# A change to a kernel

A Trainium2 kernel in Tile for eight cores. Each change is traced through the code before it is run; then its result is given, and at the end why.

## The inputs

From the reference program:

~~~python
kernel_name = 'mk_conv_seq_d2_conv_nchw128_r2_251faa'
~~~

The reference program's inputs, by name, type and shape, before any split over the cores:

~~~text
x: bfloat16 [8, 64, 64, 64]
L0_conv_k_td: bfloat16 [9, 64, 64]
L0_conv_k_dt: bfloat16 [9, 64, 64]
L0_conv_k_lr: bfloat16 [9, 64, 64]
L0_conv_k_rl: bfloat16 [9, 64, 64]
L1_conv_w_fc1: bfloat16 [16, 64]
L1_conv_ln1_w: bfloat16 [16]
L1_conv_ln1_b: bfloat16 [16]
L1_conv_w_fc2: bfloat16 [1600, 16]
L1_conv_ln2_w: bfloat16 [64]
L1_conv_ln2_b: bfloat16 [64]
L1_conv_w_expand: bfloat16 [256, 64]
L1_conv_w_shrink: bfloat16 [64, 256]
L1_conv_grn_gamma: bfloat16 [256]
L1_conv_grn_beta: bfloat16 [256]
~~~

## The kernel

This version passes the check below.

~~~python
import contextlib
from concourse import bass, mybir
from concourse.libnrt import PhysicalAddress, get_dma_mask_from_physical, logical_to_physical_core_id
from concourse.masks import make_identity
F32 = mybir.dt.float32
BF = mybir.dt.bfloat16
ALU = mybir.AluOpType
ACT = mybir.ActivationFunctionType
AX = mybir.AxisListType
CHUNKS = [(256 * j, 256) for j in range(8)]
ORDER = """
A.0.0.0 A.0.0.1 A.0.0.2 A.0.1.0 A.0.1.1 A.0.1.2 Bz.0 A.1.0.0 A.1.0.1 A.1.0.2 A.1.1.0 A.1.1.1 A.1.1.2 Bs.0 Cz.0 Cs.0 u2.0
ve.0 A.2.0.0 Bz.1 A.2.0.1 mx.0 A.2.0.2 pw.0 A.2.1.0 Bs.1 Cz.1 A.2.1.1 Cs.1 A.2.1.2 D.0 u2.1 A.3.0.0 Bz.2 ve.1 A.3.0.1
zn.0 mx.1 A.3.0.2 pw.1 A.3.1.0 A.3.1.1 Cz.2 A.3.1.2 Bz.3 Bs.2 Cs.2 u2.2 ve.2 E.0.0 E.0.1 D.1 GE.0.0 mx.2 GE.0.1 A.4.0.0
A.4.0.1 Cz.3 A.4.0.2 Bs.3 zn.1 Cs.3 A.4.1.0 Sd.0.0.2 A.4.1.1 u2.3 pw.2 Sp.0.1.3 A.4.1.2 E.1.0 ve.3 Sa.0.0.2 Sd.0.1.3
Bz.4 Bs.4 D.2 E.1.1 Cz.4 Cs.4 H.2 GE.1.0 zn.2 mx.3 Sr.0.1.3 u2.4 pw.3 E.2.0 ve.4 GE.1.1 D.3 mx.4 Sd.1.0.0 zn.3 pw.4
E.2.1 GE.2.0 Sp.2.0.5 D.4 E.3.0 H.2 GE.2.1 E.3.1 GE.3.0 GE.3.1 Sd.1.1.0 zn.4 E.4.0 GE.4.0 Sd.2.1.0 E.4.1 H.6 Sp.3.1.5 GE.4.1
Sr.2.0.5 Sd.4.0.0 Sd.3.0.2 Sr.3.1.5 Sa.3.0.2 Sa.4.1.1
"""
def input_shard_spec():
    return {"x": (("core_a", "core_b", "hbm"), None, None, None)}
def route(src_rank, arm):
    base = arm.logical - arm.logical % 8
    s = logical_to_physical_core_id(base + src_rank, arm.node_id_4, trn_type="TRN2")
    d = logical_to_physical_core_id(base, arm.node_id_4, trn_type="TRN2")
    return get_dma_mask_from_physical(s, d), PhysicalAddress.from_phys(d, node_id=arm.node_id_4)
def kernel(tc, ins, outs):
    nc = tc.nc
    ins = {k: v[tuple(slice(None) for _ in v.shape)] for k, v in ins.items()}
    out = outs[0][tuple(slice(None) for _ in range(4))]
    x = ins["x"]
    xf = x.rearrange("b c h w -> (b c) (h w)")
    with tc.sbuf_pool(name="main", bufs=1) as P, contextlib.ExitStack() as scope:
        O = P.tile([128, 2048], BF, name="O")
        every = P.tile([128, 7 * 2048], BF, name="every")
        raw = P.tile([128, 4096], BF, name="raw")
        Y = P.tile([128, 64, 36], BF, name="Y")
        Z = P.tile([128, 68, 36], BF, name="Z")
        R = P.tile([128, 32, 64], BF, name="R")
        Q = P.tile([128, 2, 34, 36], BF, name="Q")
        W = {}
        kn = ["L0_conv_k_td", "L0_conv_k_dt", "L0_conv_k_lr", "L0_conv_k_rl"]
        for n in kn:
            W[n] = P.tile([128, 5, 128], BF, name="W" + n)
        def load_w(n, e0, e1):
            k = ins[n].rearrange("t i o -> i t o")
            w = W[n][:].rearrange("p d (e o) -> p (d e) o", e=2)
            e0.dma_start(out=w[0:64, 0:9, :], in_=k)
            e1.dma_start(out=w[64:128, 1:10, :], in_=k)
        def load_x(h0, h1, e0, e1):
            e0.dma_start(out=raw[64:128, h0 * 64:h1 * 64], in_=xf[:, h0 * 64:h1 * 64])
            e1.dma_start(out=raw[0:64, h0 * 64:h1 * 64 - 1], in_=xf[:, h0 * 64 + 1:h1 * 64])
        eps = P.tile([128, 1], F32, name="eps")
        warm = P.tile([128, 1], BF, name="warm")
        w0 = W[kn[0]][:].rearrange("p d (e o) -> p (d e) o", e=2)
        nc.sync.dma_start(out=w0[0:64, 0:9, :], in_=ins[kn[0]].rearrange("t i o -> i t o"))
        load_x(0, 8, nc.scalar, nc.sync)
        pre = P.tile([128, 128], BF, name="pre")
        nc.vector.memset(pre[:], 0.0)
        nc.vector.memset(eps[:], 1e-6)
        for n in kn:
            nc.vector.memset(W[n][0:64, 4, 64:128], 0.0)
            nc.vector.memset(W[n][64:128, 0, 0:64], 0.0)
        nc.vector.memset(Y[:, :, 0:2], 0.0)
        nc.vector.memset(Y[:, :, 34:36], 0.0)
        RB = P.tile([128, 4, 36], BF, name="RB")
        nc.vector.memset(RB[:], 0.0)
        load_x(8, 64, nc.sync, nc.scalar)
        nc.scalar.activation(warm[:], eps[:], ACT.Sqrt)
        nc.gpsimd.memset(Z[:, 2:66, 0:2], 0.0)
        nc.gpsimd.memset(Z[:, 2:66, 34:36], 0.0)
        nc.gpsimd.memset(Z[:, 0:2, :], 0.0)
        nc.gpsimd.memset(Z[:, 66:68, :], 0.0)
        nc.gpsimd.memset(Q[:, :, 0, :], 0.0)
        nc.gpsimd.memset(Q[:, :, 33, :], 0.0)
        fc1 = P.tile([128, 128], BF, name="fc1")
        fst = P.tile([125, 13, 16], BF, name="fst")
        ln1 = P.tile([128, 2], BF, name="ln1")
        ln2 = P.tile([128, 2], BF, name="ln2")
        wex = P.tile([128, 2, 64], BF, name="wex")
        wsh = P.tile([128, 256], BF, name="wsh")
        for t in (fc1, ln1, ln2, wsh):
            nc.gpsimd.memset(t[:], 0.0)
        grn = P.tile([128, 2, 2], BF, name="grn")
        load_w(kn[1], nc.sync, nc.sync)
        f2 = ins["L1_conv_w_fc2"]
        nc.sync.dma_start(out=fst[:, 0:12, :], in_=f2[0:1500].rearrange("(i p) r -> p i r", p=125))
        nc.sync.dma_start(out=fst[0:100, 12, :], in_=f2[1500:1600])
        nc.sync.dma_start(out=wex[:], in_=ins["L1_conv_w_expand"].rearrange("(g p) c -> p g c", p=128))
        nc.sync.dma_start(out=wsh[0:64, :], in_=ins["L1_conv_w_shrink"])
        for p in range(2):
            nc.sync.dma_start(out=fc1[0:16, 64 * p:64 * p + 64], in_=ins["L1_conv_w_fc1"])
        for i, n in enumerate(["L1_conv_ln1_w", "L1_conv_ln1_b"]):
            nc.sync.dma_start(out=ln1[0:16, i:i + 1], in_=ins[n].rearrange("(c a) -> c a", a=1))
        for i, n in enumerate(["L1_conv_ln2_w", "L1_conv_ln2_b"]):
            nc.sync.dma_start(out=ln2[0:64, i:i + 1], in_=ins[n].rearrange("(c a) -> c a", a=1))
        for i, n in enumerate(["L1_conv_grn_gamma", "L1_conv_grn_beta"]):
            nc.sync.dma_start(out=grn[:, i, :], in_=ins[n].rearrange("(g c) -> c g", g=2))
        for n in kn[2:]:
            load_w(n, nc.sync, nc.sync)
        ident = P.tile([128, 128], BF, name="ident")
        m32 = P.tile([128, 32], BF, name="m32")
        c16 = P.tile([128, 16], BF, name="c16")
        rep = P.tile([128, 128], BF, name="rep")
        selq = P.tile([128, 4], BF, name="selq")
        bmask = P.tile([128, 128], BF, name="bmask")
        b0m = P.tile([128, 128], BF, name="b0m")
        b1m = P.tile([128, 128], BF, name="b1m")
        ones = P.tile([128, 128], F32, name="ones")
        mhalf = P.tile([128, 8], F32, name="mhalf")
        phalf = P.tile([128, 2], F32, name="phalf")
        f1c = P.tile([128, 128], F32, name="f1c")
        lnr = P.tile([128, 2], F32, name="lnr")
        fcr = P.tile([125, 13, 128], BF, name="fcr")
        Tp = P.tile([128, 64, 7, 7], BF, name="Tp")
        F = P.tile([128, 2, 3, 3, 128], BF, name="F")
        ln2f = P.tile([64, 1], F32, name="ln2f")
        mh = P.tile([128, 2, 128], BF, name="mh")
        weS = P.tile([128, 256], BF, name="weS")
        weT = P.tile([128, 256], BF, name="weT")
        weZ = P.tile([128, 2, 2, 256], BF, name="weZ")
        wsT = P.tile([128, 2, 128], BF, name="wsT")
        be = P.tile([128, 2], F32, name="be")
        bs = P.tile([128, 1], F32, name="bs")
        gam = P.tile([128, 2], F32, name="gam")
        wsg = P.tile([128, 2, 64], BF, name="wsg")
        mean4 = P.tile([128, 128], BF, name="mean4")
        onesb = P.tile([128, 128], BF, name="onesb")
        half = P.tile([128, 1], F32, name="half")
        colsum = P.tile([128, 65], F32, name="colsum")
        psum01 = P.tile([128, 1], F32, name="psum01")
        make_identity(nc, ident[:])
        nc.gpsimd.tensor_add(m32[:], ident[:, 0:32], ident[:, 32:64])
        nc.gpsimd.tensor_add(m32[:], m32[:], ident[:, 64:96])
        nc.gpsimd.tensor_add(m32[:], m32[:], ident[:, 96:128])
        nc.gpsimd.memset(c16[:], 0.0)
        nc.gpsimd.tensor_scalar(c16[0:16, :], ident[0:16, 0:16], -1.0 / 16, 1.0 / 4096, ALU.add, ALU.mult)
        for t, v in ((selq, 0.0), (bmask, 0.0), (rep, 0.0), (mh, 0.0), (weS, 0.0), (weT, 0.0), (ones, 1.0 / 64), (mean4, 1.0 / 256), (onesb, 1.0 / 64), (half, 0.5e-6), (mhalf, -0.5), (phalf, 0.5), (f1c, 0.0), (fcr, 0.0), (Tp, 0.0), (F, 0.0), (weZ, 0.0)):
            nc.gpsimd.memset(t[:], v)
        for k in range(4):
            s = slice(32 * k, 32 * k + 32)
            nc.gpsimd.memset(selq[s, k:k + 1], 1.0 / 64)
            nc.gpsimd.memset(bmask[s, s], 1.0)
            nc.gpsimd.tensor_copy(rep[0:16, 32 * k:32 * k + 16], ident[0:16, 0:16])
        for h in range(2):
            nc.gpsimd.tensor_scalar(
                mh[0:64, h, :].rearrange("p (k c) -> p k c", c=32),
                ident[0:64, 32 * h:32 * h + 32].rearrange("p (k c) -> p k c", k=1).to_broadcast([64, 4, 32]), -1.0 / 64, None, ALU.add)
        def prep(PP):
            for k in range(4):
                nc.gpsimd.tensor_copy(fcr[:, 0:12, 32 * k:32 * k + 16], fst[:, 0:12, :])
                nc.gpsimd.tensor_copy(fcr[0:100, 12, 32 * k:32 * k + 16], fst[0:100, 12, :])
                yield
            t1 = PP.tile([128, 512], F32, name="t1", tag="t")
            nc.tensor.matmul(t1[:, 0:16], fc1[:], c16[:], start=True, stop=True)
            for k in range(4):
                nc.scalar.copy(f1c[:, 32 * k:32 * k + 16], t1[:, 0:16])
            yield
            t1b = PP.tile([128, 512], F32, name="t1b", tag="t")
            nc.tensor.matmul(t1b[:, 0:2], rep[:], ln1[:], start=True, stop=True)
            nc.scalar.copy(lnr[:], t1b[:, 0:2])
            yield
            nc.gpsimd.tensor_scalar(b0m[:], bmask[:], lnr[:, 0:1], None, ALU.mult)
            nc.gpsimd.tensor_scalar(b1m[:], bmask[:], lnr[:, 1:2], None, ALU.mult)
            yield
            for k in range(4):
                tt = PP.tile([128, 512], F32, name="tt", tag="t")
                blocks = range(4 * k, min(4 * k + 4, 13))
                for j in blocks:
                    rows = 125 if j < 12 else 100
                    nc.tensor.matmul(tt[:, 125 * (j - 4 * k):125 * (j - 4 * k) + rows], fcr[0:rows, j, :], ident[0:rows, 0:rows], start=True, stop=True)
                    yield
                nch = 20 if k < 3 else 4
                nc.scalar.copy(Tp[:, 20 * k:20 * k + nch, 1:6, 1:6], tt[:, 0:25 * nch].rearrange("p (c a b) -> p c a b", a=5, b=5))
                yield
            t2 = PP.tile([128, 512], F32, name="t2", tag="t")
            nc.tensor.matmul(t2[:, 0:128], wex[:].rearrange("p g c -> p (g c)"), ident[:], start=True, stop=True)
            for g in range(2):
                nc.scalar.copy(weT[0:64, 128 * g:128 * g + 128], t2[64 * g:64 * g + 64, 0:128])
            yield
            for g in range(2):
                t3 = PP.tile([128, 512], F32, name="t3", tag="t")
                nc.tensor.matmul(t3[:, 0:64], wsh[:, 128 * g:128 * g + 128], ident[:, 0:64], start=True, stop=True)
                nc.scalar.copy(wsT[:, g, 0:64], t3[:, 0:64])
                nc.scalar.copy(wsT[:, g, 64:128], t3[:, 0:64])
                yield
            nc.scalar.copy(ln2f[:], ln2[0:64, 0:1])
            nc.scalar.mul(weS[0:64, :], weT[0:64, :], ln2f[:])
            t4 = PP.tile([128, 512], F32, name="t4", tag="t")
            for g in range(2):
                nc.tensor.matmul(t4[:, g:g + 1], weT[:, 128 * g:128 * g + 128], ln2[:, 1:2], start=True, stop=True)
            nc.scalar.copy(be[:], t4[:, 0:2])
            nc.gpsimd.tensor_copy(gam[:], grn[:, 0, :])
            for g in range(2):
                nc.scalar.mul(wsg[:, g, :], wsT[:, g, 0:64], gam[:, g:g + 1])
            yield
            t5 = PP.tile([128, 512], F32, name="t5", tag="t")
            for g in range(2):
                nc.tensor.matmul(t5[:, 0:1], wsT[:, g, :], grn[:, 1, g:g + 1], start=(g == 0), stop=(g == 1))
            nc.scalar.copy(bs[:], t5[:, 0:1])
            yield
            for h in range(2):
                t6 = PP.tile([128, 512], F32, name="t6", tag="t")
                for g in range(2):
                    nc.tensor.matmul(t6[:, 128 * g:128 * g + 128], mh[:, h, :], weS[:, 128 * g:128 * g + 128], start=True, stop=True)
                    yield
                for k in range(4):
                    s = slice(32 * k, 32 * k + 32)
                    nc.scalar.copy(weZ[s, k & 1, h, :], t6[s, 0:256])
                    yield
            for k in range(4):
                ph, pw = k >> 1, k & 1
                s = slice(32 * k, 32 * k + 32)
                for dw in range(3):
                    for ow in range(2):
                        b = 2 * (dw - 1) + pw - ow + 2
                        if not 0 <= b <= 4:
                            continue
                        for h in range(2):
                            eng = nc.gpsimd.tensor_copy if h else nc.scalar.copy
                            for oh in range(2):
                                a = 2 * (0 - 1) + ph - oh + 2
                                eng(F[s, h, dw, :, 64 * oh + 32 * ow:64 * oh + 32 * ow + 32],
                                    Tp[s, 32 * h:32 * h + 32, a + 1:a + 6:2, b + 1].rearrange("p c d -> p d c"))
                        yield
        hsq = P.tile([128, 1], BF, name="hsq")
        hv = P.tile([128, 1], F32, name="hv")
        L0 = P.tile([128, 128], BF, name="L0")
        L1 = P.tile([128, 128], BF, name="L1")
        epv = P.tile([128, 1], F32, name="epv")
        wc = P.tile([128, 2, 3, 3, 128], BF, name="wc")
        G = P.tile([128, 2, 64, 64], BF, name="G")
        ss = P.tile([128, 2, 10], F32, name="ss")
        nc.gpsimd.memset(ss[:], 0.0)
        with tc.psum_pool(name="pv", bufs=1) as PV:
            hp = PV.tile([128, 16], F32, name="hp", tag="v")
            wps = PV.tile([128, 512], F32, name="wps", tag="rp")
            def junk():
                nc.tensor.matmul(wps[:], W[kn[3]][:, 2, :], Z[:, 10:26, 2:34], start=True, stop=True)
            for i in range(7):
                nc.tensor.matmul(wps[:], pre[:], pre[:].rearrange("p (a f) -> p a f", a=1).to_broadcast([128, 4, 128]), start=True, stop=True)
            with tc.psum_pool(name="pscan", bufs=4) as PS, tc.psum_pool(name="pprep", bufs=2) as PP, tc.sbuf_pool(name="kscan", bufs=2) as KS:
                def conv(ps, n, row, start, stop):
                    for i, d in enumerate(range(5)):
                        nc.tensor.matmul(ps[:], W[n][:, d, :], row[:, d:d + 32], start=(start and i == 0), stop=(stop and i == 4))
                def keep(n, r, reps=10):
                    nc.tensor.matmul(wps[:, 0:32 * reps], W[n][:, 2, :], r[:, 2:34].rearrange("p (a m) -> p a m", a=1).to_broadcast([128, reps, 32]), start=True, stop=True)
                def ahead(n, old, alone=False):
                    ps = PS.tile([128, 32], F32, name="ps")
                    conv(ps, n, old, True, alone)
                    return ps
                count = [0]
                def relu(ps, acc=None):
                    r = RB[:, count[0] % 4, :]
                    count[0] += 1
                    if acc is None:
                        nc.vector.tensor_scalar(r[:, 2:34], ps[:], 0.0, None, ALU.max)
                    else:
                        nc.vector.tensor_scalar(r[:, 2:34], ps[:], 0.0, None, ALU.max, ALU.add, accum_out=acc)
                    return r
                todo = prep(PP)
                with tc.manual_schedule(engines={mybir.EngineType.DVE}):
                    for s0, s1 in ((0, 9),):
                        nc.vector.tensor_copy(w0[64:128, s0 + 1:s1 + 1, :], w0[0:64, s0:s1, :])
                    for pw in range(2):
                        nc.vector.tensor_copy(Y[64 * (1 - pw):64 * (1 - pw) + 64, 0, 2:34], raw[64:128, pw:64:2])
                for h0, h1 in [(8 * i, 8 * i + 8) for i in range(2, 8)]:
                    nc.scalar.copy(Y[:, h0:h1, 2:34], raw[:, 64 * h0:64 * h1:2].rearrange("p (h m) -> p h m", m=32))
                for h in range(16):
                    if h:
                        nc.vector.scalar_tensor_tensor(out=Y[:, h, 2:34], in0=ps[:], scalar=0.0, in1=raw[:, 64 * h:64 * h + 64:2], op0=ALU.max, op1=ALU.add)
                    ps = ahead(kn[0], Y[:, h, :], True)
                    keep(kn[0], Y[:, h, :], 12)
                for h in range(16, 64):
                    n = kn[0] if h < 63 else kn[1]
                    r = relu(ps)
                    ps = ahead(n, Y[:, h, :])
                    conv(ps, n, r, False, True)
                    keep(n, r)
                    nc.vector.tensor_add(Y[:, h, 2:34], Y[:, h, 2:34], r[:, 2:34])
                    if h >= 36:
                        next(todo, None)
                def rephase(h, r):
                    q, m = h & 1, h >> 1
                    for pw in range(2):
                        src = slice(64 * (1 - pw), 64 * (1 - pw) + 64)
                        dst = Z[64 * (1 - q):64 * (1 - q) + 64, 2 + pw:66:2, 2 + m]
                        if r is None:
                            nc.scalar.copy(dst, Y[src, h, 2:34])
                        else:
                            nc.vector.tensor_add(dst, Y[src, h, 2:34], r[src, 2:34])
                rephase(63, None)
                for h in range(62, 0, -1):
                    r = relu(ps)
                    ps = ahead(kn[1], Y[:, h, :])
                    conv(ps, kn[1], r, False, True)
                    keep(kn[1], r)
                    rephase(h, r)
                for pw in range(2):
                    src = slice(64 * (1 - pw), 64 * (1 - pw) + 64)
                    nc.vector.scalar_tensor_tensor(out=Z[64:128, 2 + pw:66:2, 2], in0=ps[src, :], scalar=0.0, in1=Y[src, 0, 2:34], op0=ALU.max, op1=ALU.add)
                cc = scope.enter_context(tc.collective(replica_groups=[list(range(8))], shared_outs=[every[:]], sems=len(CHUNKS)))
                ps = ahead(kn[2], Z[:, 2, :], True)
                keep(kn[2], Z[:, 2, :])
                for w in range(1, 64):
                    n = kn[2] if w < 63 else kn[3]
                    r = relu(ps)
                    ps = ahead(n, Z[:, 2 + w, :])
                    conv(ps, n, r, False, True)
                    keep(n, r)
                    nc.vector.tensor_add(Z[:, 2 + w, 2:34], Z[:, 2 + w, 2:34], r[:, 2:34])
                    next(todo, None)
                for _ in todo:
                    pass
                Rv = R[:].rearrange("p (m e) w -> p e m w", e=2)
                def column(w):
                    if w >= 2:
                        j = KS.tile([128, 32], BF, name="j")
                        nc.scalar.activation(j[:], Z[:, 2 + w, 2:34], ACT.Copy, accum_out=colsum[:, w:w + 1])
                    for b in range(2):
                        for q in range(2):
                            hf = 1 - q
                            dst = Rv[64 * b:64 * b + 64, q, :, w]
                            src = Z[64 * hf:64 * hf + 64, 2 + w, 2 + 16 * b:18 + 16 * b]
                            if b == hf:
                                nc.scalar.copy(dst, src)
                            else:
                                nc.gpsimd.tensor_copy(dst, src)
                j = KS.tile([128, 32], BF, name="j")
                nc.scalar.activation(j[:], Z[:, 3, 2:34], ACT.Copy, accum_out=colsum[:, 64:65])
                column(63)
                ms = scope.enter_context(contextlib.ExitStack())
                for w in range(62, -1, -1):
                    if w == 1:
                        ms.enter_context(tc.manual_schedule(engines={mybir.EngineType.PE, mybir.EngineType.Activation, mybir.EngineType.DVE, mybir.EngineType.Pool}))
                    col = Z[:, 2 + w, 2:34]
                    if w:
                        r = relu(ps, colsum[:, 1:2] if w == 1 else None)
                        ps = ahead(kn[3], Z[:, 2 + w, :])
                        conv(ps, kn[3], r, False, True)
                        keep(kn[3], r)
                        if w == 1:
                            nc.vector.tensor_reduce(out=psum01[:], in_=colsum[:, 1:65], axis=AX.X, op=ALU.add)
                        nc.vector.tensor_add(col, col, r[:, 2:34])
                    else:
                        nc.vector.scalar_tensor_tensor(out=col, in0=ps[:], scalar=0.0, in1=col, op0=ALU.max, op1=ALU.add, accum_out=colsum[:, 0:1])
                    if w >= 1:
                        column(w)
                    if w % 16 == 0:
                        for kb in range(4):
                            ph, pw = kb >> 1, kb & 1
                            for h in range(2):
                                s0 = 64 * (1 - ph) + 32 * h
                                nc.sync.dma_start(out=Q[32 * kb:32 * kb + 32, h, 1 + w // 2:9 + w // 2, :], in_=Z[s0:s0 + 32, 2 + w + pw:18 + w:2, :])
            for i, c in enumerate((psum01[:], colsum[:, 0:1])):
                nc.tensor.matmul(hp[:, 0:1], f1c[:], c, start=(i == 0), stop=(i == 1))
            with tc.psum_pool(name="pz", bufs=2) as PZ, tc.psum_pool(name="pe", bufs=2) as PE_, tc.sbuf_pool(name="wk", bufs=4) as K:
                vp = PZ.tile([128, 2, 256], F32, name="z")
                junk()
                nc.scalar.activation(hsq[:], hp[:, 0:1], ACT.Square)
                nc.vector.tensor_scalar(L0[:], b0m[:], hp[:, 0:1], None, ALU.mult)
                nc.tensor.matmul(vp[:, 0, 0:1], onesb[:], hsq[:], start=True, stop=True)
                junk()
                nc.scalar.activation(hv[:], vp[:, 0, 0:1], ACT.Sqrt, bias=eps[:])
                nc.scalar.activation(warm[:], be[:, 0:1], ACT.Gelu)
                nc.vector.scalar_tensor_tensor(out=L1[:], in0=b1m[:], scalar=hv[:], in1=L0[:], op0=ALU.mult, op1=ALU.add)
                parts = [(24, 8), (16, 8), (8, 8), (4, 4), (0, 4)]
                T = [{} for _ in parts]
                def A(k, h, dw):
                    q, nw = parts[k]
                    n = 32 * nw
                    t = T[k]
                    if (h, dw) == (0, 0):
                        t["z"] = PZ.tile([128, 2, 256], F32, name="z")
                    for dh in range(3):
                        nc.tensor.matmul(t["z"][:, h, 0:n].rearrange("p (w m) -> p w m", m=32), wc[:, h, dw, dh, :],
                                         Q[:, h, q + dw:q + dw + nw, 1 + dh:33 + dh], start=(dw == 0 and dh == 0), stop=(dw == 2 and dh == 2))
                def Bz(k):
                    n = 32 * parts[k][1]
                    t = T[k]
                    t["zc"] = K.tile([128, 2, 256], BF, name="zc")
                    nc.scalar.copy(t["zc"][:, :, 0:n], t["z"][:, :, 0:n])
                def Bs(k):
                    n = 32 * parts[k][1]
                    t = T[k]
                    t["sq"] = K.tile([128, 2, 256], BF, name="sq")
                    zc = t["zc"][:, :, 0:n]
                    nc.vector.tensor_mul(t["sq"][:, :, 0:n], zc, zc)
                def stat(k, i, d):
                    v = T[k]["v"]
                    for b in range(parts[k][1] // 4):
                        for h in range(2):
                            nc.tensor.matmul(v[:, i, 4 * b:4 * b + 4], d[:, h, 128 * b:128 * b + 128], selq[:], start=(h == 0), stop=(h == 1))
                def Cz(k):
                    T[k]["v"] = PV.tile([128, 2, 8], F32, name="v", tag="v")
                    stat(k, 1, T[k]["zc"])
                def Cs(k):
                    stat(k, 0, T[k]["sq"])
                def u2(k):
                    t = T[k]
                    t["u2"] = K.tile([128, 8], F32, name="u2")
                    m = parts[k][1]
                    nc.scalar.activation(t["u2"][:, 0:m], t["v"][:, 1, 0:m], ACT.Square)
                def ve(k):
                    t = T[k]
                    t["ve"] = K.tile([128, 8], F32, name="ve")
                    m = parts[k][1]
                    nc.vector.scalar_tensor_tensor(out=t["ve"][:, 0:m], in0=t["v"][:, 0, 0:m], scalar=1.0, in1=t["u2"][:, 0:m], op0=ALU.mult, op1=ALU.subtract)
                def mx(k):
                    t = T[k]
                    m = parts[k][1]
                    nc.gpsimd.tensor_scalar(t["ve"][:, 0:m], t["ve"][:, 0:m], 0.0, epv[:], ALU.max, ALU.add)
                def pw(k):
                    t = T[k]
                    m = parts[k][1]
                    t["rs"] = K.tile([128, 8], BF, name="rs")
                    nc.gpsimd.tensor_tensor(t["rs"][:, 0:m], t["ve"][:, 0:m], mhalf[:, 0:m], ALU.pow)
                def D(k):
                    t = T[k]
                    n = 32 * parts[k][1]
                    rs = t["rs"]
                    rp = PV.tile([128, 256], F32, name="rp", tag="rp")
                    for b in range(n // 128):
                        for j in range(4):
                            nc.tensor.matmul(rp[32 * j:32 * j + 32, 128 * b:128 * b + 128], rs[:, 4 * b + j:4 * b + j + 1].to_broadcast([128, 32]), ident[:], start=True, stop=True)
                    t["rp"] = rp
                def zn(k):
                    t = T[k]
                    n = 32 * parts[k][1]
                    rp = t["rp"]
                    t["zn"] = K.tile([128, 2, 256], BF, name="zn")
                    nc.vector.tensor_mul(t["zn"][:, :, 0:n], rp[:, 0:n].rearrange("p (h f) -> p h f", h=1).to_broadcast([128, 2, n]), t["zc"][:, :, 0:n])
                def E(k, g):
                    t = T[k]
                    nw = parts[k][1]
                    n = 32 * nw
                    t[g] = PE_.tile([128, 2, 512], F32, name="e", tag="e")
                    ev = t[g][:, :, 0:2 * n].rearrange("p h (m w e) -> p h e w m", e=2, w=nw)
                    for pw in range(2):
                        for h in range(2):
                            for ph in range(2):
                                s = slice(64 * ph, 64 * ph + 64)
                                nc.tensor.matmul(ev[:, ph, pw], weZ[s, pw, h, 128 * g:128 * g + 128], t["zn"][s, h, 0:n], start=(h == 0), stop=(h == 1))
                def ws(k):
                    q, nw = parts[k]
                    return slice(2 * q, 2 * q + 2 * nw)
                def GE(k, g):
                    nw = parts[k][1]
                    gv = G[:, g, :, ws(k)].rearrange("p (m e) w -> p e m w", e=2)
                    nc.scalar.activation(gv, T[k][g][:, :, 0:64 * nw].rearrange("p e (m w) -> p e m w", w=2 * nw), ACT.Gelu, bias=be[:, g:g + 1])
                def sums(k, g, m):
                    n = 2 * parts[k][1]
                    first = {0: "d", 1: "a", 2: "d", 3: "d", 4: "a", 5: "p"}[m]
                    if m in (0, 1, 5):
                        todo = [(first, slice(0, 64), k)]
                    else:
                        todo = [(first, slice(0, 32), k), ({2: "a", 3: "p", 4: "p"}[m], slice(32, 64), 5 + k)]
                    return n, {e: (hs, ss[:, g, j:j + 1]) for e, hs, j in todo}
                def Sd(k, g, m):
                    n, w = sums(k, g, m)
                    hs, acc = w["d"]
                    gw = G[:, g, hs, ws(k)]
                    jk = K.tile([128, 64, 16], BF, name="jkd")
                    nc.vector.tensor_tensor_reduce(out=jk[:, hs, 0:n], in0=gw, in1=gw, scale=1.0, scalar=0.0, op0=ALU.mult, op1=ALU.add, accum_out=acc)
                def Sa(k, g, m):
                    n, w = sums(k, g, m)
                    hs, acc = w["a"]
                    jk = K.tile([128, 64, 16], BF, name="jka")
                    nc.scalar.activation(jk[:, hs, 0:n], G[:, g, hs, ws(k)], ACT.Square, accum_out=acc)
                def Sp(k, g, m):
                    n, w = sums(k, g, m)
                    hs, acc = w["p"]
                    c = hs.stop - hs.start
                    T[k]["p", g] = K.tile([128, 1024], BF, name="jkp")
                    gw = G[:, g, hs, ws(k)]
                    nc.gpsimd.tensor_mul(T[k]["p", g][:, 0:c * n].rearrange("p (h w) -> p h w", w=n), gw, gw)
                def Sr(k, g, m):
                    n, w = sums(k, g, m)
                    hs, acc = w["p"]
                    c = (hs.stop - hs.start) * n
                    jk = K.tile([128, 1024], BF, name="jkr")
                    nc.vector.tensor_scalar(jk[:, 0:c], T[k]["p", g][:, 0:c], 1.0, None, ALU.mult, ALU.add, accum_out=acc)
                def H(k):
                    if "h" not in T[0]:
                        T[0]["h"] = PZ.tile([128, 2, 256], F32, name="z")
                    for i in range(k):
                        nc.tensor.matmul(T[0]["h"][:, 0, :], W[kn[3]][:, 2, :], Z[:, 2:10, 2:34], start=True, stop=True)
                kc = K.tile([128, 6, 384], BF, name="kc")
                kps = [None] * 6
                def kp(i):
                    if i in (0, 1, 3):
                        t = PE_.tile([128, 2, 512], F32, name="kp", tag="e")[:, 0, :]
                    elif i == 2:
                        t = PZ.tile([128, 2, 256], F32, name="z")[:].rearrange("p a b -> p (a b)")
                    else:
                        t = PV.tile([128, 512], F32, name="kps", tag=("rp", "v")[i - 4])[:]
                    kps[i] = t[:, 0:384]
                    nc.tensor.matmul(kps[i], L1[:], F[:, i // 3, i % 3].rearrange("p a b -> p (a b)"), start=True, stop=True)
                def mask(i, eng, src):
                    eng.tensor_mul(wc[:, i // 3, i % 3].rearrange("p a (k c) -> p (a k) c", c=32),
                                   src.rearrange("p (k c) -> p k c", c=32),
                                   m32[:].rearrange("p (k c) -> p k c", k=1).to_broadcast([128, 12, 32]))
                def direct(i):
                    mask(i, nc.vector, kps[i])
                def staged(i, eng):
                    nc.scalar.copy(kc[:, i, :], kps[i])
                    mask(i, eng, kc[:, i, :])
                kp(0)
                direct(0)
                kp(1)
                direct(1)
                kp(2)
                kp(4)
                kp(5)
                staged(2, nc.vector)
                staged(4, nc.gpsimd)
                kp(3)
                direct(3)
                staged(5, nc.vector)
                nc.vector.tensor_scalar(epv[:], hv[:], hv[:], 1e-6, ALU.mult, ALU.mult)
                column(0)
                run = {f.__name__: f for f in (A, Bz, Bs, Cz, Cs, u2, ve, mx, pw, D, zn, E, GE, Sd, Sa, Sp, Sr, H)}
                for step_ in ORDER.split():
                    f, *args = step_.split(".")
                    run[f](*map(int, args))
                s2 = P.tile([128, 2], F32, name="s2")
                gx = P.tile([128, 2], BF, name="gx")
                rn = P.tile([128, 1], F32, name="rn")
                wg = P.tile([128, 2, 64], F32, name="wg")
                wf = P.tile([128, 2, 64], BF, name="wf")
                mp = PV.tile([128, 1], F32, name="mp", tag="v")
                nc.tensor.matmul(mp[:], ones[:], half[:], start=True, stop=False)
                mpool = PV.tile([128, 512], F32, name="mpool", tag="rp")
                nc.vector.tensor_reduce(out=s2[:], in_=ss[:], axis=AX.X, op=ALU.add)
                nc.gpsimd.tensor_tensor(gx[:], s2[:], phalf[:, 0:2], ALU.pow)
                def grn_tail():
                    for g in range(2):
                        nc.tensor.matmul(mp[:], mean4[:], gx[:, g:g + 1], start=False, stop=(g == 1))
                    nc.vector.tensor_mul(wg[:], wsg[:], gx[:].rearrange("p (g a) -> p g a", a=1).to_broadcast([128, 2, 64]))
                    nc.vector.reciprocal(rn[:], mp[:])
                    nc.vector.scalar_tensor_tensor(out=wf[:], in0=wg[:], scalar=rn[:], in1=wsT[:, :, 0:64], op0=ALU.mult, op1=ALU.add)
            Gf = G[:].rearrange("p g h w -> p g (h w)")
            Rf = R[:].rearrange("p h w -> p (h w)")
            subs = [(0, 128), (128, 128), (256, 256), (512, 512), (1024, 512), (1536, 512)]
            with tc.psum_pool(name="po", bufs=6) as PO:
                o = []
                for s0, n in subs:
                    o.append(PO.tile([128, 512], F32, name="o"))
                    nc.tensor.matmul(o[-1][:, 0:n], ident[:], Rf[:, s0:s0 + n], start=True, stop=False)
                def warmup(reps):
                    for i in range(reps):
                        nc.tensor.matmul(mpool[:, 0:256], W[kn[3]][:, 2, :], Z[:, 2:10, 2:34], start=True, stop=True)
                warmup(2)
                grn_tail()
                warmup(6)
                for i, (s0, n) in enumerate(subs):
                    for g in range(2):
                        for b in range(2):
                            f0 = 2048 * b + s0
                            nc.tensor.matmul(o[i][64 * b:64 * b + 64, 0:n], wf[:, g, :], Gf[:, g, f0:f0 + n], start=False, stop=(g == 1))
                    for c in range(0, n, 256):
                        m = min(n, 256)
                        if i % 2:
                            nc.scalar.activation(O[:, s0 + c:s0 + c + m], o[i][:, c:c + m], ACT.Identity, bias=bs[:])
                        else:
                            nc.vector.tensor_scalar(O[:, s0 + c:s0 + c + m], o[i][:, c:c + m], bs[:], None, ALU.add)
        ms.close()
        ms.enter_context(tc.manual_schedule(engines={mybir.EngineType.SP, mybir.EngineType.Activation, mybir.EngineType.Pool}))
        of = out.rearrange("r c h w -> r c (h w)")
        for arm in tc.SwitchCoreId([mybir.EngineType.Pool, mybir.EngineType.SP]):
            rank = arm.logical % 8
            if rank:
                mask, pa = route(rank, arm)
                for j, (s0, n) in enumerate(CHUNKS):
                    e0 = 7 * s0 + (rank - 1) * n
                    cc.remote_dma(every[:, e0:e0 + n], O[:, s0:s0 + n], remote_sem=cc.sems[j], pid=pa.pnc, routing_id=pa.rid, dma_engine_mask=mask)
            else:
                cc.wait_entry_barrier(synchronizes=[])
                inc = sum(bin(route(r, arm)[0]).count("1") for r in range(1, 8))
                for j, (s0, n) in enumerate(CHUNKS):
                    cc.wait_inc(cc.sems[j], inc, acquire=[every[:, 7 * s0:7 * (s0 + n)]])
                ob = of.rearrange("r c (b f) -> r b c f", b=2)
                def others(j):
                    s0, n = CHUNKS[j]
                    for b in range(2):
                        nc.sync.dma_start(
                            out=ob[1:8, b, :, s0:s0 + n].rearrange("r c f -> c r f"),
                            in_=every[64 * b:64 * b + 64, 7 * s0:7 * (s0 + n)].rearrange("p (r f) -> p r f", r=7))
                def own(f0, f1):
                    nc.sync.dma_start(out=ob[0, :, :, f0:f1], in_=O[:, f0:f1])
                own(0, 512)
                own(512, 1280)
                others(0)
                own(1280, 2048)
                for j in range(1, 8):
                    others(j)
~~~

## The check

Each version is built for the chip and then run in the instruction-level simulator with its race detector on. The run must end, and the outputs must be finite and agree with the reference within bounds. A version can fail by a data race, a semaphore race, a deadlock, NaN or inf, wrong values, a read of memory that it has not written, or a refusal by the build. The simulator fills memory that was never written with NaN and refuses most reads of bytes that still belong to an earlier tile. Tile gives a tile its slot at its first write; tiles of one tag take their slots in the order in which the code first writes them, while other ready work may be reordered; a deadlock over slots is found when the kernel is built.

## Change 1, to the kernel above

~~~diff
--- before.py
+++ after.py
@@ -436,11 +436,10 @@
                     n = 32 * nw
                     t[g] = PE_.tile([128, 2, 512], F32, name="e", tag="e")
                     ev = t[g][:, :, 0:2 * n].rearrange("p h (m w e) -> p h e w m", e=2, w=nw)
-                    for pw in range(2):
-                        for h in range(2):
-                            for ph in range(2):
-                                s = slice(64 * ph, 64 * ph + 64)
-                                nc.tensor.matmul(ev[:, ph, pw], weZ[s, pw, h, 128 * g:128 * g + 128], t["zn"][s, h, 0:n], start=(h == 0), stop=(h == 1))
+                    for h in range(2):
+                        for b in range(4):
+                            s = slice(32 * b, 32 * b + 32)
+                            nc.tensor.matmul(ev[:, b >> 1, b & 1], weZ[s, b & 1, h, 128 * g:128 * g + 128], t["zn"][s, h, 0:n], start=(h == 0), stop=(h == 1))
                 def ws(k):
                     q, nw = parts[k]
                     return slice(2 * q, 2 * q + 2 * nw)
~~~

### Trace

1. The diff has one hunk, in `E(k, g)`. The loops `pw, h, ph` over 64-partition slices become `h, b` over 32-partition slices `32*b`. It touches matmul reads of `weZ` and `t["zn"]`, and the order of writes and start flags in the PSUM tile of tag "e". Each call still issues 8 matmuls. No semaphore, tag, shape or allocation changes.

2. Are the new operands the right data? `weZ` is zeroed and then filled by `nc.scalar.copy(weZ[s, k & 1, h, :], t6[s, 0:256])` for each 32-block k. The old 64-row slice ph at parity pw therefore holds one nonzero block, k = 2*ph+pw. New block b reads `weZ[s, b & 1, h, ...]` on partitions 32b to 32b+31 and writes `ev[:, b >> 1, b & 1]`. For b=0,1,2,3 the targets (ph,pw) are (0,0), (0,1), (1,0), (1,1), matching the nonzero blocks. Only zero products are dropped, so the intended sum is unchanged.

3. Are the slices legal? `lhsT` is [32,128] and `rhs` is [32,n], both starting at partition 0, 32, 64 or 96. The Trainium skill's TensorE page gives those as the allowed row-tile starts. The output keeps 128 partitions and n columns: 256 for k=0..2, 128 for k=3,4. `zn` writes all 128 partitions of `t["zn"][:, :, 0:n]`, so every row read has a writer. Nothing fails here.

4. Which banks are written? `PE_.tile([128, 2, 512], F32)` holds 4096 bytes per partition: two banks of 2048. `ev` puts ph on the axis of size 2, so ph=0 is bank 0 of the tile and ph=1 is bank 1. The parity `pw` is the `e=2` axis inside one bank. At nw=8 the column is 16m+2w+e, so pw=0 takes even columns and pw=1 odd columns of the same 2 KiB. Blocks b=0,1 share bank 0; b=2,3 share bank 1.

5. How did the old order treat the written bits? For bank 0 it was (pw0,h0,start), (pw0,h1,add), (pw1,h0,start), (pw1,h1,add). The second start came after the even columns were complete. A start clears bits but not data, so the even result survived.

6. What does the new order do for k=0, g=0?
 - h=0, b=0: `start=(h == 0)` is true. Bank 0's bits are cleared, even columns are written with the h=0 product, and their bits are set.
 - h=0, b=1: start is true again in the same bank and all four quadrants. Every bit of bank 0 is cleared, the even columns' included; odd columns are written and their bits set.
 - h=0, b=2 and b=3: the same happens in bank 1.
 - h=1, b=0: start is false. The even-column bits are clear, so the matmul overwrites the h=0 partial sum instead of adding.
 - h=1, b=1: the odd-column bits are set, so this adds correctly.
 - h=1, b=2 overwrites and b=3 adds, likewise.
 The PSUM page of the Trainium skill states this rule: a second `first_mm` in a bank and quadrant clears the open group's bits, so its next matmul overwrites, with no error raised.

7. Does a later trip restore it? A middle call, E(2,0), has the same n=256. The last, E(4,1), has n=128 with columns 8m+2w+e, so both parities still share a bank. Every call loses the h=0 half for pw=0, that is 32 of 64 channels at every even output column. The values are finite, since the columns were written.

8. Does the loss reach the output? `GE` reads the tile through Gelu into `G`. The sums `Sd`, `Sa` and `Sp` and the final matmuls with `wf` read `G`, and `O` is stored. No line recomputes the lost part, so half the columns carry a wrong branch and the sums of squares for `gx` are off everywhere.

9. Is there also a bank conflict? b=0 and b=1 are adjacent matmuls of different row tiles into one bank × quadrant. The PSUM page warns that row tiles may not do this at once, and Tile gives two TensorE instructions only queue order. The old code kept one row tile per bank. This is a real hazard on the chip. Whether the race detector distinguishes row tiles within the PE queue is not shown by any printed line.

10. Slots and waits: tag "e" is still first written at the first matmul of each call, in the same call order, so no slot cycle arises.

11. Weighing: the lost partial sum is certain on every schedule and follows from the flags alone. The row-tile conflict is possible and would be reported as a race if the detector models it. The forecast is finite wrong values, with the bank conflict as the main alternative.

Verdict before the run: it gives wrong values (chance of passing: 3 in 100).

### Result

The version failed with a data race.

~~~text
concourse.bass_interp.WorkerRaceCondition: Worker process crashed during simulation: 1 (exit code 1), 2 (exit code 1), 3 (exit code 1), 4 (exit code 1), 5 (exit code 1), 6 (exit code 1), 7 (exit code 1), 8 (exit code 1)
Worker 1 raised bass_rust.PsumBankConflict: PSUM bank conflict (core 0): PE WRITE(e_4541) and the earlier PE WRITE(e_4541) both use PSUM bank 6, partitions 0-31, and nothing orders them: the earlier instruction is PE instruction #5670 and engine PE is only synchronized with PE instructions through #5616. PSUM collision: two Tensor Engine matmuls from different row tiles (stationary operands at SBUF partitions 0 and 32, tiling mode 32x128) write the same PSUM bank quadrant (partitions 0-127 and 0-127) without ordering. The PE array runs different row tiles of one tiling mode concurrently; on tr [cut]
Prior Instruction I-4542 :  PE Matmult out=[dt.float32@e_4541_set:[[1024, 128], [2, 8], [16, 32]]] in=[dt.bfloat16@zn_4507_set:[[512, 32], [1, 256]], dt.bfloat16@weZ_186_set:[[1024, 32], [1, 128]]] start_tensor_calc=True stop_tensor_calc=False tile_size=(32, 128) tile_position=(0, 0) ldweights=False  layer=timed_kernel
Current Instruction I-4543 :  PE Matmult out=[dt.float32@e_4541_set+1:[[1024, 128], [2, 8], [16, 32]]] in=[dt.bfloat16@zn_4507_set+16384:[[512, 32], [1, 256]], dt.bfloat16@weZ_186_set+33280:[[1024, 32], [1, 128]]] start_tensor_calc=True stop_tensor_calc=False tile_size=(32, 128) tile_position=(32, 0) ldweights=False  layer=timed_kernel
Prior Instruction Traceback:
File "kernel.py", line 524, in kernel
run[f](*map(int, args))
File "kernel.py", line 442, in E
nc.tensor.matmul(ev[:, b >> 1, b & 1], weZ[s, b & 1, h, 128 * g:128 * g + 128], t["zn"][s, h, 0:n], start=(h == 0), stop=(h == 1))
~~~

## Trying a fix

Step 9 found it: I-4542 and I-4543 are `b=0` and `b=1` of `E`, row tiles 0 and 32, both in bank 6. Blocks 2 and 3 share a bank likewise. A repair needs a wait between parities; `pw` outermost also ends step 6's lost sums. The message is cut.

~~~diff
--- before.py
+++ after.py
@@ -437,8 +437,11 @@
                     t[g] = PE_.tile([128, 2, 512], F32, name="e", tag="e")
                     ev = t[g][:, :, 0:2 * n].rearrange("p h (m w e) -> p h e w m", e=2, w=nw)
-                    for h in range(2):
-                        for b in range(4):
-                            s = slice(32 * b, 32 * b + 32)
-                            nc.tensor.matmul(ev[:, b >> 1, b & 1], weZ[s, b & 1, h, 128 * g:128 * g + 128], t["zn"][s, h, 0:n], start=(h == 0), stop=(h == 1))
+                    for pw in range(2):
+                        if pw:
+                            nc.vector.tensor_copy(t[g][:, :, 1:2], t[g][:, :, 0:1])
+                        for h in range(2):
+                            for b in (pw, pw + 2):
+                                s = slice(32 * b, 32 * b + 32)
+                                nc.tensor.matmul(ev[:, b >> 1, b & 1], weZ[s, b & 1, h, 128 * g:128 * g + 128], t["zn"][s, h, 0:n], start=(h == 0), stop=(h == 1))
                 def ws(k):
                     q, nw = parts[k]
~~~

The VectorE copy reads column 0 of both banks after blocks 0 and 2, and writes column 1, which blocks 1 and 3 overwrite with `start`. Both edges overlap in bytes, so the row tiles are ordered by waits. Even sums are complete before the second start. The 32-row slices stay, and no slot or space is added. The new risk is the VectorE order under `manual_schedule`, but every dependency points backwards in `ORDER`, so a deadlock is unlikely. Chance of passing: 88 in 100.

The patched version passed the check.

The run confirms that the waits through the `tensor_copy` order the row tiles and that `pw` outermost keeps the sums; no run tried either part alone, and the patched version was not run on a chip. It cures the fault. It gives up the overlap of the two parities' row tiles: TensorE waits on VectorE once in every `E` call. A wait is not the only repair, as "A repair needs a wait between parities" had it. Another place is the tile's shape: four banks, one per row tile, would need no wait between parities, but would need tag "e" cut to one buffer; no run tried it.

## Why change 1 failed

The rule that decides the case is on the PSUM page of the Trainium skill: different row tiles may not write one bank × quadrant at the same time, and software must order them. Queue order on TensorE is not enough.

Before the change, `slice(64 * ph, 64 * ph + 64)` with `ev[:, ph, pw]` gave each row tile its own 2 KiB bank, so matmuls that shared a bank shared a row tile.

A chip would be harmed: the page reports error 1004 for such writes at four or more fp32 columns in one tiling mode.

The trace in hindsight. Step 9 found the reported fault, but closed it with "Whether the race detector distinguishes row tiles within the PE queue is not shown". Step 11 then ranked it below the lost partial sum as merely "possible". The check's list of failures names a data race, the cited page makes ordering software's duty, and no printed line orders b=0 against b=1. The conflict arises at the second matmul of the first `E` call, before any output could be compared, so it should have come first.

Step 6 is sound by the page's `first_mm` rule. The lost sum was never seen in a run, because the simulation stopped earlier. The patched version does not have it: `pw` outermost finishes each bank's even columns before the next start there.

Step 3's "Nothing fails here" holds for operand legality only.

To carry over. When a matmul is split into smaller row tiles, list the bank and quadrants each row tile writes: two row tiles of one tiling mode in one bank × quadrant with nothing ordering them are a collision, not something PE queue order settles. Check separately whether a second start falls inside an open accumulation group of that bank.
